# A change to a kernel

A Trainium2 kernel in raw Bass. Each change is traced through the code before it is run; then its result is given, and at the end why.

## The inputs

The reference program's inputs, by name, type and shape:

~~~text
x: float32 [4, 1024, 512]
ctx_1024: float32 [4, 64, 512]
mask_BxSxS2_bk0: bool [4, 1024, 64]
L0_attn_in_proj_w: float32 [2048, 512]
L0_attn_conv_w: float32 [1024, 128, 4]
L0_attn_conv_b: float32 [1024]
L0_attn_ln_g: float32 [1024]
L0_attn_ln_b: float32 [1024]
L0_attn_fc_w: float32 [512, 1024]
L0_attn_fc_b: float32 [512]
L0_attn_cproj_w: float32 [1024, 512]
L0_attn_cproj_b: float32 [1024]
L0_attn_out_w: float32 [512, 1024]
L0_xattn_Wq: float32 [512, 512]
L0_xattn_bq: float32 [512]
L0_xattn_Wk: float32 [512, 512]
L0_xattn_bk: float32 [512]
L0_xattn_Wv: float32 [512, 512]
L0_xattn_bv: float32 [512]
L0_xattn_Wo: float32 [512, 512]
L0_xattn_bo: float32 [512]
L0_ffn_Wg: float32 [512, 8]
L0_ffn_We: float32 [512, 512]
L0_ffn_be: float32 [512]
~~~

## The kernel

This version passes the check below. Parts that the changes do not touch are left out, as marked.

~~~python
from contextlib import ExitStack
import concourse.bass as bass
from concourse import mybir
ALU = mybir.AluOpType
ACT = mybir.ActivationFunctionType
AX = mybir.AxisListType
F32 = mybir.dt.float32
F16 = mybir.dt.float16
BF16 = mybir.dt.bfloat16
P = 128
B, S, D = 4, 1024, 512
I = 1024
MID = 512
TAPS, GROUPS = 4, 8
KEYS, HEADS = 64, 8
E = 8
CAP = B * S // E
EPS = 1e-5
TILE = 512
SUBS = TILE // P
HALVES = S // TILE
TILES = B * HALVES
KD = D // P
KI = I // P
HALO = TAPS - 1
BSUBS = S // P
NSUB = B * BSUBS
PAIRS = HEADS // 2
BIG = 1e30
W_SCALE = 2.0 ** 8
LN_SCALE = 2.0 ** 8
P_SCALE = 2.0 ** 6
H_SCALE = 2.0 ** 7
MID_SCALE = 2.0 ** 6
W2_SCALE = H_SCALE * W_SCALE / MID_SCALE
PROB_SCALE = 2.0 ** 12
def carry(dve, pad, *waits):
    for s, v in waits:
        at_least(dve, s, v)
    dve.memset(pad, 0.0)
def at_least(eng, sem, value):
    if isinstance(value, int) and value <= 0:
        return
    eng.wait_ge(sem, value)
def product3(pe, out, chunks, start=True, stop=True):
    last = len(chunks) - 1
    for n, (l_hi, l_lo, r_hi, r_lo) in enumerate(chunks):
        pe.matmul(out, l_hi, r_hi, start=start and n == 0, stop=False)
        pe.matmul(out, l_hi, r_lo, start=False, stop=False)
        mm = pe.matmul(out, l_lo, r_hi, start=False, stop=stop and n == last)
    return mm
# ... lines 52 to 54 left out
):
    x_v = x.rearrange("b (h s p) d -> b h p s d", h=HALVES, p=P)
    x1_dram = nc.dram_tensor("x1_scratch", (B * HALVES, P, SUBS, D), F32).ap()
    out_v = out.rearrange("b (s p) d -> (b s) p d", p=P)
    m_dram = nc.dram_tensor("m_scratch", (B, P, 2, KD, HEADS * KEYS), F16).ap()
    vw_dram = nc.dram_tensor("vw_scratch", (B, P, 2, PAIRS, D), F16).ap()
    top = ExitStack()
    with top:
        def sem(name):
            return top.enter_context(nc.semaphore(name))
        def sb_in(stack):
            return lambda name, shape, dt=F32: stack.enter_context(nc.sbuf_tensor(name, shape, dt))
        bank = [top.enter_context(nc.psum_tensor(f"bank{n}", [P, 512], F32)) for n in range(8)]
        sb = sb_in(top)
        ident = sb("ident", [P, P])
# ... lines 70 to 78 left out
        xT = sb("xT", [P, 2, KD, TILE], F16)
# ... lines 80 to 85 left out
        fc_w = conv_fc_w[:, 2 * GROUPS * TAPS * P:].rearrange("p (t k n) -> p t k n", t=2, k=KI)
# ... lines 87 to 91 left out
        out_w = mb("out_w", [P, 2, KI, D], F16)
        w2 = mb("w2", [P, 2, KD, D], F16)
        fc_g_row = mb("fc_g_row", [P, MID])
        fc_b_row = mb("fc_b_row", [P, MID])
        out_b_row = mb("out_b_row", [P, D])
# ... lines 97 to 119 left out
        OUT_BANK = [6, 7, 2, 3]
        FC_SQ = (H_SCALE * W_SCALE) ** 2
        XT_B, MT_B, ST_B = bank[4], bank[5], bank[7]
        def transpose_x(pe, t, s):
            pe.wait_ge(xn_done, SUBS * t + s + 1)
            at_least(pe, xt_lo, SUBS * t + s)
            for k in range(KD):
                tr = pe.transpose(XT_B[:, k * P:(k + 1) * P], xn[:, s, k * P:(k + 1) * P], ident[:, :])
            tr.then_inc(xt_tr, 1)
        def xt_hi_part(act, t, s):
            act.wait_ge(xt_tr, SUBS * t + s + 1)
            at_least(act, ipg, GROUPS * t)
            act.activation(xT[:, 0, :, s * P:(s + 1) * P],
                           XT_B[:, :].rearrange("p (k n) -> p k n", k=KD), ACT.Copy)\
               .then_inc(xt_hi, 1)
        def normalise_x(act, t, half, s):
            if s == 0:
                act.wait_ge(nb_done, t + 1)
                at_least(act, xt_tr, SUBS * t)
            act.activation(xn[:, s, :], xs[:, half, s, :], ACT.Identity, bias=nb[:, s:s + 1],
                           scale=rs[:, s:s + 1]).then_inc(xn_done, 1)
        def ln_stats(dve, t, half, s, b_use):
            if s == 0:
                dve.wait_ge(x_landed[half], 16 * (b_use + 1))
            dve.bn_stats(bn[:, s, :], xs[:, half, s, :]).then_inc(bn_done, 1)
        def ln_var(dve, t):
            carry(dve, pad_dve[:, :], (bn_done, SUBS * t + SUBS), (xn_done, SUBS * t))
            for s in range(SUBS):
                ins = dve.bn_aggr(mv[:, s, :], bn[:, s, :])
            ins.then_inc(mv_done, 1)
            dve.wait_ge(mv_done, t + 1)
            dve.tensor_scalar(nm[:, :], mv[:, :, 0], -1.0, None, ALU.mult).then_inc(nm_done, 1)
            dve.tensor_scalar(va[:, :], mv[:, :, 1], EPS, LN_SCALE ** -2, ALU.add, ALU.mult)\
               .then_inc(va_done, 1)
        def xt_lo_part(dve, t, s):
            dve.wait_ge(xt_hi, SUBS * t + s + 1)
            r = slice(s * P, (s + 1) * P)
            dve.tensor_tensor(xT[:, 1, :, r], XT_B[:, :].rearrange("p (k n) -> p k n", k=KD),
                              xT[:, 0, :, r], ALU.subtract).then_inc(xt_lo, 1)
        def ln_factors(pool, t):
            pool.wait_ge(va_done, t + 1)
            pool.wait_ge(nm_done, t + 1)
            pool.tensor_tensor(rs[:, :], va[:, :], mhalf[:, :], ALU.pow).then_inc(rs_done, 1)
            at_least(pool, rs_done, t + 1)
            pool.tensor_tensor(nb[:, :], nm[:, :], rs[:, :], ALU.mult).then_inc(nb_done, 1)
        def residual(pool, t, half):
            for s in range(SUBS):
                pool.wait_ge(xn_done, SUBS * t + s + 1)
                pool.tensor_tensor(xs[:, half, s, :], xs[:, half, s, :], out_b_row[:, :], ALU.add)\
                    .then_inc(resid_done, 1)
        prep = ExitStack()
        pb = sb_in(prep)
        raw0 = pb("raw0", [P, KD * 2 * I])
        raw1 = pb("raw1", [P, 4 * KD * D])
        kbd, vbd = [xs[:, h, :, :].rearrange("p c (b n) -> p c b n", b=B) for h in range(2)]
        ctx = xn[:, 0:2, :].rearrange("p s d -> p (s d)").rearrange("p (k n) -> p k n", k=KD)
        vw_stage = pb("vw_stage", [P, 2, 2, D], F16)
        vec_col = pb("vec_col", [P, 3 * KD])
        vec = pb("vec", [P, 4 * KI + 3 * KD])
        g256 = pb("g256", [P, KI])
        tri_f = xn[:, 2, 0:P]
        conv_bv, ln_gv, ln_bv, cproj_bv = [vec[:, n * KI:(n + 1) * KI] for n in range(4)]
# ... lines 182 to 184 left out
        raw_fc = raw0[:, KD * I:2 * KD * I].rearrange("p (k n) -> p k n", k=KI)
        wk_r, wv_r, wq_r, wo_r = [raw1[:, n * KD * D:(n + 1) * KD * D].rearrange("p (k n) -> p k n", k=KD)
                                  for n in range(4)]
        m_stage = [raw1[:, n * KD * D:(n + 1) * KD * D].bitcast(F16).rearrange(
            "p (b t n) -> p b t n", b=B, t=2) for n in range(2)]
        raw_out = raw1[:, 0:KI * D].rearrange("p (k n) -> p k n", k=KI)
        raw_cproj = raw1[:, KI * D:2 * KI * D].rearrange("p (k n) -> p k n", k=KI)
        names = ["small", "ctx", "wk", "wv", "wq", "wo", "in0", "in1", "conv", "fc", "outw", "cproj"]
        landed = {n: sem(f"landed_{n}") for n in names}
        SMALL = 12
        p_const = sem("p_const")
        p_job = sem("p_job")
        p_hi = sem("p_hi")
        p_evac = sem("p_evac")
        p_whi = sem("p_whi")
        p_wlo = sem("p_wlo")
        p_vec = sem("p_vec")
        m_stored = [sem(f"m_stored{n}") for n in range(2)]
        vw_stored = [sem(f"vw_stored{n}") for n in range(2)]
        K_JOB, V_JOB, HB_JOB, M_JOB = 0, KD, 2 * KD, 2 * KD + PAIRS
        FC_COL_JOB = M_JOB + KD * PAIRS
        VW_JOB = FC_COL_JOB + 1
        FC_ROW_JOB = VW_JOB + B * PAIRS
        OUT_COL_JOB = FC_ROW_JOB + 2
        OUT_ROW_JOB = OUT_COL_JOB + 2
        W2_JOBS = [OUT_COL_JOB + 1] + [OUT_ROW_JOB + m for m in range(1, KD)]
        JOBS = W2_JOBS[-1] + 1
        def job_bank(n):
            return bank[(n - JOBS) % 8]
        IN_N, CONV_N, FC_N, OUT_N = KD, 2, KI, 2
        FC_PIECE, CONV_PIECE = 0, FC_N
        OUT_PIECE, IN_PIECE = FC_N + CONV_N, FC_N + CONV_N + OUT_N
        PIECES = IN_PIECE + IN_N
# ... lines 218 to 231 left out
        def m_out(n):
            m, c = n // PAIRS, n % PAIRS
            return m_stage[m % 2][:, :, :, c * P:(c + 1) * P]
        def vw_out(n):
            return vw_stage[:, n % 2, :, :]
        def prep_over(eng):
            eng.wait_ge(p_evac, JOBS)
            eng.wait_ge(p_wlo, PIECES)
            for n in range(2):
                eng.wait_ge(vw_stored[n], 16 * B * PAIRS // 2)
        def prep_sp(sp):
            kn = "(k p) n -> p k n"
            sp.dma_start(ctx, ctxT.rearrange(kn, p=P)).then_inc(landed["ctx"], 16)
            sp.dma_start(wk_r, Wk.rearrange(kn, p=P)).then_inc(landed["wk"], 16)
            for n, v in enumerate([conv_b, ln_g, ln_b, cproj_b]):
                sp.dma_start(vec[:, n * KI:(n + 1) * KI], v).then_inc(landed["small"], 16)
            for n, v in enumerate([bq, bk, bv]):
                sp.dma_start(vec[:, 4 * KI + n * KD:4 * KI + (n + 1) * KD], v).then_inc(landed["small"], 16)
            sp.dma_start(ident[:, :], ident_in).then_inc(landed["small"], 16)
            sp.dma_start(tri_f, tri_in).then_inc(landed["small"], 16)
            sp.dma_start(prio[:, :], prio_in).then_inc(landed["small"], 16)
            sp.dma_start(masku[:, :, :], mask).then_inc(landed["small"], 16)
            sp.dma_start(fc_b_row[:, :], fc_b.partition_broadcast(P)).then_inc(landed["small"], 16)
            sp.dma_start(wv_r, Wv.rearrange(kn, p=P)).then_inc(landed["wv"], 16)
            sp.dma_start(wq_r, WqT.rearrange(kn, p=P)).then_inc(landed["wq"], 16)
            sp.dma_start(raw_fc, fc_wT.rearrange(kn, p=P)).then_inc(landed["fc"], 16)
            sp.dma_start(wo_r, Wo.rearrange(kn, p=P)).then_inc(landed["wo"], 16)
            sp.dma_start(raw_conv, conv_wT).then_inc(landed["conv"], 16)
            for m in range(KD):
                sp.wait_ge(p_evac, M_JOB + PAIRS * (m + 1))
                for b in range(B):
                    sp.dma_start(m_dram[b, :, :, m, :], m_stage[m % 2][:, b, :, :]).then_inc(m_stored[m % 2], 16)
            sp.dma_start(xs[:, 0, :, :], x_v[0, 0]).then_inc(x_landed[0], 16)
            sp.wait_ge(m_stored[0], 16 * B * KD // 2)
            sp.wait_ge(m_stored[1], 16 * B * KD // 2)
            sp.dma_start(raw_out, out_wT.rearrange(kn, p=P)).then_inc(landed["outw"], 16)
            for n in range(B * PAIRS):
                sp.wait_ge(p_evac, VW_JOB + n + 1)
                sp.dma_start(vw_dram[n // PAIRS, :, :, n % PAIRS, :], vw_out(n)).then_inc(vw_stored[n % 2], 16)
            sp.dma_start(raw_cproj, cproj_w.rearrange(kn, p=P)).then_inc(landed["cproj"], 16)
            sp.wait_ge(p_whi, OUT_PIECE)
            sp.wait_ge(p_wlo, OUT_PIECE)
            in_v = in_wT.rearrange(kn, p=P)
            for n in range(2):
                sp.dma_start(raw_in[:, 2 * n:2 * n + 2, :], in_v[:, 2 * n:2 * n + 2, :]).then_inc(landed[f"in{n}"], 16)
            sp.dma_start(xs[:, 1, :, :], x_v[0, 1]).then_inc(x_landed[1], 16)
        def prep_pool(pool):
            pool.memset(kbd, 0.0).then_inc(p_const, 1)
            pool.memset(vbd, 0.0).then_inc(p_const, 1)
            pool.memset(ones_b[:, :], 1.0).then_inc(p_const, 1)
            pool.memset(mhalf[:, :], -0.5).then_inc(p_const, 1)
            pool.memset(zero[:, :], 0.0).then_inc(p_const, 1)
            pool.wait_ge(p_const, 5)
            ln_factors(pool, 0)
        def prep_pe(pe):
            def slot(n):
                at_least(pe, p_evac, n - 7)
                return job_bank(n)
            def column_to_row(o, c0):
                for c in range(KD):
                    mm = pe.matmul(o[:, c * P:(c + 1) * P], vec_col[:, c0 + c:c0 + c + 1].to_broadcast([P, P]),
                                   ident[:, :], start=True, stop=True)
                return mm
            pe.wait_ge(landed["ctx"], 16)
            for job, name, w in ((K_JOB, "wk", wk_r), (V_JOB, "wv", wv_r)):
                pe.wait_ge(landed[name], 16)
                for m in range(KD):
                    o = slot(job + m)[:, 0:B * KEYS]
                    for k in range(KD):
                        mm = pe.matmul(o, w[:, k, m * P:(m + 1) * P], ctx[:, k, :],
                                       start=(k == 0), stop=(k == KD - 1))
                    mm.then_inc(p_job, 1)
            pe.wait_ge(p_evac, K_JOB + KD)
            for c in range(PAIRS):
                o = slot(HB_JOB + c)
                pe.matmul(o[:, :], bqv[:, c:c + 1].to_broadcast([P, P]), kbd[:, c, :, :].rearrange("p b n -> p (b n)"),
                          start=True, stop=True).then_inc(p_job, 1)
            pe.wait_ge(landed["wq"], 16)
            for m in range(KD):
                for c in range(PAIRS):
                    o = slot(M_JOB + PAIRS * m + c)
                    pe.matmul(o[:, :], wq_r[:, c, m * P:(m + 1) * P], kbd[:, c, :, :].rearrange("p b n -> p (b n)"),
                              start=True, stop=True).then_inc(p_job, 1)
            pe.wait_ge(landed["fc"], 16)
            gb = vec[:, KI:3 * KI].rearrange("p (v k) -> p k v", v=2)
            o = slot(FC_COL_JOB)
            for m in range(KD):
                for k in range(KI):
                    mm = pe.matmul(o[:, 2 * m:2 * m + 2], raw_fc[:, k, m * P:(m + 1) * P], gb[:, k, :],
                                   start=(k == 0), stop=(k == KI - 1))
            mm.then_inc(p_job, 1)
            pe.wait_ge(landed["wo"], 16)
            pe.wait_ge(p_evac, V_JOB + KD)
            for b in range(B):
                for c in range(PAIRS):
                    o = slot(VW_JOB + PAIRS * b + c)
                    pe.matmul(o[:, :], vbd[:, c, b, :], wo_r[:, c, :], start=True, stop=True).then_inc(p_job, 1)
            pe.wait_ge(p_evac, FC_COL_JOB + 1)
            for v in range(2):
                column_to_row(slot(FC_ROW_JOB + v), KD * v).then_inc(p_job, 1)
            pe.wait_ge(landed["outw"], 16)
            o = slot(OUT_COL_JOB)
            for m in range(KD):
                for k in range(KI):
                    mm = pe.matmul(o[:, m:m + 1], raw_out[:, k, m * P:(m + 1) * P], cproj_bv[:, k:k + 1],
                                   start=(k == 0), stop=(k == KI - 1))
            mm.then_inc(p_job, 1)
            pe.wait_ge(landed["cproj"], 16)
            for m in range(KD):
                o = slot(W2_JOBS[m])
                for k in range(KI):
                    if m == KD - 1 and k == KI // 2:
                        transpose_x(pe, 0, 2)
                    mm = pe.matmul(o[:, :], raw_cproj[:, k, m * P:(m + 1) * P], raw_out[:, k, :],
                                   start=(k == 0), stop=(k == KI - 1))
                mm.then_inc(p_job, 1)
                if m == 0:
                    pe.wait_ge(p_evac, OUT_COL_JOB + 1)
                    column_to_row(slot(OUT_ROW_JOB), 2 * KD).then_inc(p_job, 1)
                if m == 1:
                    pe.wait_ge(p_evac, OUT_ROW_JOB + 1)
                    transpose_x(pe, 0, 0)
                if m == 2:
                    transpose_x(pe, 0, 1)
            transpose_x(pe, 0, 3)
            pe.wait_ge(p_whi, PIECES)
            pe.wait_ge(p_wlo, PIECES)
        def prep_act(act):
            def split(n):
                hi, lo, raw, scale = piece(n)
                act.activation(hi, raw, ACT.Copy, scale=scale).then_inc(p_whi, 1)
            for m in range(KD):
                for c in range(PAIRS):
                    n = PAIRS * m + c
                    act.wait_ge(p_job, M_JOB + n + 1)
                    if m < 2:
                        act.wait_ge(p_evac, V_JOB + KD)
                    else:
                        act.wait_ge(m_stored[m % 2], 16 * B)
                    act.activation(m_out(n)[:, :, 0, :], job_bank(M_JOB + n)[:, :].rearrange("p (b n) -> p b n", b=B),
                                   ACT.Copy).then_inc(p_hi, 1)
                if m == 0:
                    act.wait_ge(landed["fc"], 16)
                    act.wait_ge(p_vec, 2)
                for k in (2 * m, 2 * m + 1):
                    split(FC_PIECE + k)
            for n in range(B * PAIRS):
                act.wait_ge(p_job, VW_JOB + n + 1)
                if n >= 2:
                    act.wait_ge(vw_stored[n % 2], 16 * (n // 2))
                act.activation(vw_out(n)[:, 0, :], job_bank(VW_JOB + n)[:, :],
                               ACT.Copy, scale=W_SCALE).then_inc(p_hi, 1)
                if n == 0:
                    act.wait_ge(landed["conv"], 16)
                if n in (0, 4):
                    split(CONV_PIECE + n // 4)
            act.wait_ge(landed["outw"], 16)
            for n in range(OUT_N):
                split(OUT_PIECE + n)
            for s in range(SUBS):
                normalise_x(act, 0, 0, s)
            for m in range(KD):
                if m >= 2:
                    xt_hi_part(act, 0, m - 2)
                if m == KD - 1:
                    act.wait_ge(landed["in1"], 16)
                    split(IN_PIECE + 2)
                    split(IN_PIECE + 3)
                    xt_hi_part(act, 0, 2)
                act.wait_ge(p_job, W2_JOBS[m] + 1)
                act.activation(w2[:, 0, m, :], job_bank(W2_JOBS[m])[:, :], ACT.Copy, scale=W2_SCALE).then_inc(p_hi, 1)
                if m == 1:
                    act.wait_ge(landed["in0"], 16)
                    split(IN_PIECE)
                    split(IN_PIECE + 1)
            xt_hi_part(act, 0, 3)
        def prep_dve(dve):
            def split(n):
                hi, lo, raw, scale = piece(n)
                dve.wait_ge(p_whi, n + 1)
                dve.scalar_tensor_tensor(lo, raw, scale, hi, ALU.mult, ALU.subtract).then_inc(p_wlo, 1)
            dve.memset(ones1[:, :], 1.0).then_inc(p_vec, 1)
            dve.wait_ge(landed["small"], 16 * SMALL)
            dve.tensor_scalar(g256[:, :], ln_gv, W_SCALE, None, ALU.mult).then_inc(p_vec, 1)
            dve.tensor_scalar(conv_bs[:, :], conv_bv, P_SCALE * W_SCALE, None, ALU.mult).then_inc(p_vec, 1)
            dve.tensor_copy(tri[:, :], tri_f).then_inc(p_vec, 1)
            for job, bd, bias, scale, const in ((K_JOB, kbd, bkv, 0.125 * W_SCALE, 1), (V_JOB, vbd, bvv, 1.0, 2)):
                dve.wait_ge(p_const, const)
                for m in range(KD):
                    dve.wait_ge(p_job, job + m + 1)
                    for q in range(2):
                        r = slice(64 * q, 64 * q + 64)
                        ins = dve.tensor_scalar(
                            bd[r, m, :, r], job_bank(job + m)[r, 0:B * KEYS].rearrange("p (b n) -> p b n", b=B),
                            bias[r, m:m + 1], scale, ALU.add, ALU.mult)
                    ins.then_inc(p_evac, 1)
            for c in range(PAIRS):
                dve.wait_ge(p_job, HB_JOB + c + 1)
                dve.tensor_scalar(hbias[:, :, c * P:(c + 1) * P],
                                  job_bank(HB_JOB + c)[:, :].rearrange("p (b n) -> p b n", b=B),
                                  1.0 / W_SCALE, None, ALU.mult).then_inc(p_evac, 1)
            for m in range(KD):
                for c in range(PAIRS):
                    n = PAIRS * m + c
                    dve.wait_ge(p_hi, n + 1)
                    dve.tensor_tensor(m_out(n)[:, :, 1, :], job_bank(M_JOB + n)[:, :].rearrange("p (b n) -> p b n", b=B),
                                      m_out(n)[:, :, 0, :], ALU.subtract).then_inc(p_evac, 1)
                for k in (2 * m, 2 * m + 1):
                    split(FC_PIECE + k)
            dve.wait_ge(p_job, FC_COL_JOB + 1)
            dve.tensor_copy(vec_col[:, 0:2 * KD].rearrange("p (v m) -> p m v", v=2),
                            job_bank(FC_COL_JOB)[:, 0:2 * KD].rearrange("p (m v) -> p m v", v=2)).then_inc(p_evac, 1)
            for n in range(B * PAIRS):
                dve.wait_ge(p_hi, KD * PAIRS + n + 1)
                dve.scalar_tensor_tensor(vw_out(n)[:, 1, :], job_bank(VW_JOB + n)[:, :], W_SCALE,
                                         vw_out(n)[:, 0, :], ALU.mult, ALU.subtract).then_inc(p_evac, 1)
                if n in (0, 4):
                    split(CONV_PIECE + n // 4)
            dve.wait_ge(p_job, FC_ROW_JOB + 1)
            dve.tensor_scalar(fc_g_row[:, :], job_bank(FC_ROW_JOB)[:, :], H_SCALE * W_SCALE, None, ALU.mult)\
               .then_inc(p_evac, 1)
            dve.wait_ge(p_job, FC_ROW_JOB + 2)
            dve.tensor_tensor(fc_b_row[:, :], job_bank(FC_ROW_JOB + 1)[:, :], fc_b_row[:, :], ALU.add)\
               .then_inc(p_evac, 1)
            for s in range(SUBS):
                ln_stats(dve, 0, 0, s, 0)
            ln_var(dve, 0)
            dve.wait_ge(p_job, OUT_COL_JOB + 1)
            dve.tensor_copy(vec_col[:, 2 * KD:3 * KD], job_bank(OUT_COL_JOB)[:, 0:KD]).then_inc(p_evac, 1)
            for n in range(OUT_N):
                split(OUT_PIECE + n)
            for m in range(KD):
                if m >= 2:
                    xt_lo_part(dve, 0, m - 2)
                if m == KD - 1:
                    split(IN_PIECE + 2)
                    split(IN_PIECE + 3)
                    xt_lo_part(dve, 0, 2)
                dve.wait_ge(p_hi, (KD + B) * PAIRS + m + 1)
                dve.scalar_tensor_tensor(w2[:, 1, m, :], job_bank(W2_JOBS[m])[:, :], W2_SCALE,
                                         w2[:, 0, m, :], ALU.mult, ALU.subtract).then_inc(p_evac, 1)
                if m == 0:
                    dve.wait_ge(p_job, OUT_ROW_JOB + 1)
                    dve.tensor_copy(out_b_row[:, :], job_bank(OUT_ROW_JOB)[:, :]).then_inc(p_evac, 1)
                if m == 1:
                    split(IN_PIECE)
                    split(IN_PIECE + 1)
# ... lines 479 to 500 left out
        def a_sp(sp):
            def tile(b, half, rows):
                t = HALVES * b + half
                sp.wait_ge(x1_done, SUBS * t + SUBS)
                sp.dma_start(x1_dram[t], x1o[:, :, :]).then_inc(x1_stored, 16)
                sp.dma_start(xs[:, half, :, :], rows).then_inc(x_landed[half], 16)
# ... lines 507 to 515 left out
            for n in range(B):
                if n == B // 2:
                    sp.wait_ge(fc_done, TILES * SUBS)
                sp.dma_start(vw_w[:, n], vw_dram[n]).then_inc(vw_landed[n], 16)
                if n + 1 < B:
                    sp.dma_start(m_w[:, n + 1], m_dram[n + 1]).then_inc(m_landed[n + 1], 16)
            tile(B - 1, 1, x1_dram[1])
        def a_pe(pe):
            def in_proj(t, g, gate_half):
# ... lines 525 to 534 left out
                product3(pe, o[:, :], [(in_w[:, 0, k, c:c + P], in_w[:, 1, k, c:c + P],
                                        xT[:, 0, k, :], xT[:, 1, k, :]) for k in range(KD)])\
                    .then_inc(ipg if gate_half else iph, 1)
            def conv(t, g):
                o = bank[2 + g % 2]
                if g < 2:
                    at_least(pe, x1_done, SUBS * t)
                else:
                    pe.wait_ge(h_done, GROUPS * t + g - 1)
                pe.wait_ge(p_halo, GROUPS * t + g + 1)
                pe.wait_ge(p_ready, GROUPS * t + g + 1)
                product3(pe, o[:, :], [(conv_w[:, 0, g, k, :], conv_w[:, 1, g, k, :],
                                        pp[:, g % 2, 0, k:k + TILE], pp[:, g % 2, 1, k:k + TILE])
                                       for k in range(TAPS)]).then_inc(conv_done, 1)
            def fc(t, s):
                if s == 0:
                    pe.wait_ge(p_lo_done, GROUPS * t + GROUPS)
# ... lines 552 to 556 left out
                for g in range(KI):
                    if s == 0:
                        pe.wait_ge(h_lo, GROUPS * t + g + 1)
                    mm = product3(pe, bank[s][:, :], [(hT[:, 0, g, r], hT[:, 1, g, r],
                                                       fc_w[:, 0, g, :], fc_w[:, 1, g, :])],
                                  start=(g == 0), stop=(g == KI - 1))
                mm.then_inc(fc_done, 1)
            def stats(t):
                pe.wait_ge(h_sum, GROUPS * t + GROUPS)
                pe.wait_ge(q_sum, GROUPS * t + GROUPS)
                for n, v in enumerate((hsum, qsum)):
                    for s in range(SUBS):
                        c = n * SUBS + s
                        mm = pe.matmul(ST_B[:, c:c + 1], v[:, s * P:(s + 1) * P], ones1[:, :],
                                       start=True, stop=True)
                mm.then_inc(stats_done, 1)
            def out_h(t, s):
                if s == 1:
                    pe.wait_ge(ln2_e2, t + 1)
                elif s >= 2:
                    pe.wait_ge(t_done, SUBS * t + s + 1)
                r = slice(s * P, (s + 1) * P)
                mm = product3(pe, bank[OUT_BANK[s]][:, :],
                              [(hT[:, 0, g, r], hT[:, 1, g, r], out_w[:, 0, g, :], out_w[:, 1, g, :])
                               for g in range(KI)], stop=False)
                if s == SUBS - 1:
                    mm.then_inc(h_used, 1)
            def transpose_m(t, s):
                pe.wait_ge(silu_done, SUBS * t + s + 1)
                pe.wait_ge(mt_lo, SUBS * t + s)
                for k in range(KD):
                    tr = pe.transpose(MT_B[:, k * P:(k + 1) * P], mm_s[:, s, k * P:(k + 1) * P], ident[:, :])
                tr.then_inc(mt_tr, 1)
            def out_m(t, s):
                pe.wait_ge(mt_lo, SUBS * t + s + 1)
                product3(pe, bank[OUT_BANK[s]][:, :],
                         [(mT[:, s % 2, 0, k, :], mT[:, s % 2, 1, k, :], w2[:, 0, k, :], w2[:, 1, k, :])
                          for k in range(KD)], start=False).then_inc(out_done, 1)
            def tile(b, half):
# ... lines 596 to 622 left out
                out_m(t, 3)
            pe.wait_ge(p_vec, 1)
            for half in range(HALVES):
                tile(0, half)
# ... lines 627 to 631 left out
        def a_act(act):
            def mt_hi_part(t, s):
                act.wait_ge(mt_tr, SUBS * t + s + 1)
                at_least(act, out_done, SUBS * t + max(s - 1, 0))
                act.activation(mT[:, s % 2, 0, :, :], MT_B[:, :].rearrange("p (k n) -> p k n", k=KD),
                               ACT.Copy, scale=MID_SCALE).then_inc(mt_hi, 1)
            def silu_m(t, s):
                act.wait_ge(u_done, SUBS * t + s + 1)
                at_least(act, mt_tr, SUBS * t)
                act.activation(mm_s[:, s, :], ub[:, s % 2, :], ACT.Silu).then_inc(silu_done, 1)
# ... lines 642 to 702 left out
            def h_part(t, g):
                n = GROUPS * t + g + 1
                before = GROUPS * t + max(g - 1, 0)
                dve.wait_ge(conv_done, n)
                dve.wait_ge(gate_done, n)
                at_least(dve, h_hi, before)
                at_least(dve, h_sq, before)
                at_least(dve, h_sum, before)
                dve.scalar_tensor_tensor(hh[:, g % 2, :], bank[2 + g % 2][:, :], conv_bs[:, g:g + 1],
                                         gate[:, g % 2, :], ALU.add, ALU.mult).then_inc(h_done, 1)
            def h_lo_part(t, g):
                dve.wait_ge(h_hi, GROUPS * t + g + 1)
                dve.scalar_tensor_tensor(hT[:, 1, g, :], hh[:, g % 2, :], H_SCALE / (P_SCALE * W_SCALE),
                                         hT[:, 0, g, :], ALU.mult, ALU.subtract).then_inc(h_lo, 1)
            def ln2_stats(t):
                dve.wait_ge(stats_done, t + 1)
                dve.tensor_scalar(mneg[:, :], ST_B[:, 0:SUBS], -1.0 / (P_SCALE * W_SCALE * I), None, ALU.mult)\
                   .then_inc(ln2_mneg, 1)
                dve.tensor_scalar(e2[:, :], ST_B[:, SUBS:2 * SUBS], FC_SQ / I, EPS * FC_SQ, ALU.mult, ALU.add)\
                   .then_inc(ln2_e2, 1)
                dve.wait_ge(ln2_mneg, t + 1)
                dve.scalar_tensor_tensor(msq[:, :], mneg[:, :], FC_SQ, mneg[:, :], ALU.mult, ALU.mult)\
                   .then_inc(ln2_msq, 1)
                dve.wait_ge(ln2_msq, t + 1)
                dve.wait_ge(ln2_e2, t + 1)
                dve.tensor_tensor(v2[:, :], e2[:, :], msq[:, :], ALU.subtract).then_inc(ln2_v, 1)
            def tu(t, s):
                n = SUBS * t + s + 1
                dve.wait_ge(fc_done, n)
                dve.scalar_tensor_tensor(tb[:, s % 2, :], fc_g_row[:, :], mneg[:, s:s + 1], bank[s][:, :],
                                         ALU.mult, ALU.add).then_inc(t_done, 1)
                if s == 0:
                    dve.wait_ge(ln2_r, t + 1)
                dve.wait_ge(t_done, n)
                at_least(dve, silu_done, SUBS * t + max(s - 1, 0))
                dve.scalar_tensor_tensor(ub[:, s % 2, :], tb[:, s % 2, :], r2[:, s:s + 1], fc_b_row[:, :],
                                         ALU.mult, ALU.add).then_inc(u_done, 1)
            def mt_lo_part(t, s):
                dve.wait_ge(mt_hi, SUBS * t + s + 1)
                dve.scalar_tensor_tensor(mT[:, s % 2, 1, :, :], MT_B[:, :].rearrange("p (k n) -> p k n", k=KD),
                                         MID_SCALE, mT[:, s % 2, 0, :, :], ALU.mult, ALU.subtract)\
                   .then_inc(mt_lo, 1)
            def x1_part(t, half, s):
                dve.wait_ge(out_done, SUBS * t + s + 1)
                if s == 0:
                    dve.wait_ge(resid_done, SUBS * t + SUBS)
                    at_least(dve, x1_stored, 16 * t)
                dve.scalar_tensor_tensor(x1o[:, s, :], bank[OUT_BANK[s]][:, :], 1.0 / (H_SCALE * W_SCALE),
                                         xs[:, half, s, :], ALU.mult, ALU.add).then_inc(x1_done, 1)
# ... lines 752 to 823 left out
        RING = BSUBS
# ... lines 825 to 853 left out
        S_SCALE = 1.0 / (LN_SCALE * W_SCALE)
        PV_SCALE = 1.0 / (PROB_SCALE * W_SCALE)
# ... lines 856 to 879 left out
        STEPS_TAIL = WE_AT
        def real(j):
            return not isinstance(j, int) or 0 <= j < NSUB
        AHEAD = SUBS
        def fresh(j):
            return not isinstance(j, int) or AHEAD <= j < NSUB
        def a_over(eng):
            eng.wait_ge(x1_done, TILES * SUBS)
        def steps(eng, body, loaded=lambda eng: None):
            for k in range(BSUBS):
                body(0, k, lambda d: k - d)
            loaded(eng)
            with eng.Fori(1, B) as b:
                for k in range(BSUBS):
                    body(b, k, lambda d: b * BSUBS + (k - d))
            for k in range(STEPS_TAIL):
                body(B, k, lambda d: NSUB + k - d)
# ... lines 897 to 902 left out
            def step(b, k, j):
                if not isinstance(b, int):
                    sp.wait_ge(out_stored[k], 16 * b)
                    sp.dma_start(xr[:, k, :], x1_dram[b * HALVES + k // SUBS, :, k % SUBS, :])\
                      .then_inc(x1_landed[k], 16)
                y = j(WE_AT)
                if real(y):
                    sp.wait_ge(y_done, y + 1)
                    slot = (k - WE_AT) % RING
                    yb = b if k >= WE_AT else b - 1
                    sp.dma_start(out_v[yb * BSUBS + slot], xr[:, slot, :]).then_inc(out_stored[slot], 16)
# ... lines 914 to 917 left out
            def transpose4(dst, src, done):
                for c in range(KD):
                    tr = pe.transpose(dst[:, c * P:(c + 1) * P], src[:, c * P:(c + 1) * P], ident[:, :])
                tr.then_inc(done, 1)
            def pairs(lhs, rhs, chunks):
                return [(lhs[:, 0, c, :], lhs[:, 1, c, :], rhs[:, 0, c, :], rhs[:, 1, c, :])
                        for c in range(chunks)]
            def batch_of(w, b):
                return w[:, b] if isinstance(b, int) else w[:, bass.ds(b, 1)].rearrange("p b t k n -> p (b t) k n")
# ... lines 927 to 978 left out
            def all_loaded(pe):
                for n in range(1, B):
                    pe.wait_ge(m_landed[n], 16)
                    pe.wait_ge(vw_landed[n], 16)
            steps(pe, step, all_loaded)
        def b_act(act):
            def split_weights():
                act.wait_ge(w_landed["we"], 16)
                act.activation(we_w[:, 0, :, :], we_raw[:, :, :], ACT.Copy, scale=W_SCALE).then_inc(c_hi, 1)
                act.wait_ge(w_landed["wg"], 16)
                act.activation(wg_w[:, 0, :, :], wg_raw[:, :, :], ACT.Copy, scale=W_SCALE).then_inc(c_hi, 1)
                act.wait_ge(w_landed["be"], 16)
                act.activation(be_hi[:, :], be_raw[:, :], ACT.Copy, scale=W_SCALE).then_inc(c_hi, 1)
            def normalise(n, q, src, xn, rs, nb, nb_done, tr, xn_done):
                act.wait_ge(nb_done, n + 1)
                at_least(act, tr, n - 1)
                act.activation(xn[:, q, :], src, ACT.Identity, bias=nb[:, q:q + 1], scale=rs[:, q:q + 1])\
                   .then_inc(xn_done, 1)
            def hi_part(n, tr, dst, src, done, scale=1.0):
                act.wait_ge(tr, n + 1)
                act.activation(dst, src[:, :].rearrange("p (k n) -> p k n", k=KD), ACT.Copy, scale=scale)\
                   .then_inc(done, 1)
# ... lines 1001 to 1031 left out
            def factors(n, q, va, nm, rs, nb, va_done, nm_done, rs_done, xn_done, nb_done):
                pool.wait_ge(va_done, n + 1)
                pool.wait_ge(nm_done, n + 1)
                at_least(pool, xn_done, n - 1)
                pool.tensor_tensor(rs[:, q:q + 1], va[:, q:q + 1], mhalf[:, 0:1], ALU.pow).then_inc(rs_done, 1)
                pool.wait_ge(rs_done, n + 1)
                pool.tensor_tensor(nb[:, q:q + 1], nm[:, q:q + 1], rs[:, q:q + 1], ALU.mult).then_inc(nb_done, 1)
# ... lines 1039 to 1092 left out
            def stats(n, q, src, bn_, mv, nm, va, bn_done, mv_done, nm_done, va_done, nb_done):
                dve.bn_stats(bn_[:, :], src).then_inc(bn_done, 1)
                carry(dve, pad_dve[:, :], (bn_done, n + 1))
                dve.bn_aggr(mv[:, q, :], bn_[:, :]).then_inc(mv_done, 1)
                dve.wait_ge(mv_done, n + 1)
                at_least(dve, nb_done, n - 1)
                dve.tensor_scalar(nm[:, q:q + 1], mv[:, q, 0:1], -1.0, None, ALU.mult).then_inc(nm_done, 1)
                dve.tensor_scalar(va[:, q:q + 1], mv[:, q, 1:2], EPS, LN_SCALE ** -2, ALU.add, ALU.mult)\
                   .then_inc(va_done, 1)
            def lo_part(n, hi, slot, src, done, scale=1.0):
                dve.wait_ge(hi, n + 1)
                dve.scalar_tensor_tensor(slot[:, 1], src[:, :].rearrange("p (k n) -> p k n", k=KD), scale,
                                         slot[:, 0], ALU.mult, ALU.subtract).then_inc(done, 1)
# ... lines 1106 to 1189 left out
            def _(sp):
                prep_sp(sp)
                a_sp(sp)
                b_sp(sp)
            @block.tensor
            def _(pe):
                prep_pe(pe)
                a_pe(pe)
                b_pe(pe)
            @block.scalar
            def _(act):
                prep_act(act)
                a_act(act)
                b_act(act)
            @block.vector
            def _(dve):
                prep_dve(dve)
                a_dve(dve)
                b_dve(dve)
            @block.gpsimd
            def _(pool):
                prep_pool(pool)
                a_pool(pool)
                b_pool(pool)
        phb.close()
def kernel(**inputs):
# ... lines 1216 to 1220 left out
    def columns(v):
        return v.reshape(-1, P).T
    conv = g["L0_attn_conv_w"].reshape(GROUPS, P, P, TAPS)
    layout = {
# ... lines 1225 to 1250 left out
        "prio": _np.tile(_np.arange(E, 0, -1, dtype=_np.float32), (P, 1)),
# ... lines 1252 to 1254 left out
    for name, a in layout.items():
        a = _np.ascontiguousarray(a)
        arrays[f"in_{name}_dram"] = a
        args.append(nc.dram_tensor(f"in_{name}_dram", a.shape, _mybir.dt.from_np(a.dtype), kind="ExternalInput").ap())
    args.append(nc.dram_tensor("out_0_dram", (B, S, D), F32, kind="ExternalOutput").ap())
# ... lines 1260 to 1263 left out
~~~

## The check

Each version is built for the chip and then run in the instruction-level simulator with its race detector on. The run must end, and the outputs must be finite and agree with the reference within bounds. A version can fail by a data race, a semaphore race, a deadlock, NaN or inf, wrong values, a read of memory that it has not written, or a refusal by the build. The simulator fills memory that was never written with NaN and refuses most reads of bytes that still belong to an earlier tile.

## Change 1, to the kernel above

~~~diff
--- before.py
+++ after.py
@@ -173,8 +173,10 @@
         raw1 = pb("raw1", [P, 4 * KD * D])
         kbd, vbd = [xs[:, h, :, :].rearrange("p c (b n) -> p c b n", b=B) for h in range(2)]
         ctx = xn[:, 0:2, :].rearrange("p s d -> p (s d)").rearrange("p (k n) -> p k n", k=KD)
-        vw_stage = pb("vw_stage", [P, 2, 2, D], F16)
-        vec_col = pb("vec_col", [P, 3 * KD])
+        VW_SLOTS = 4
+        vw_stage = xT[:, :, :, :].rearrange("p t k n -> p (t k) n").rearrange("p (s t) n -> p s t n", s=VW_SLOTS)
+        ones16 = pb("ones16", [P, P], F16)
+        cb16 = pb("cb16", [P, 2, KI], F16)
         vec = pb("vec", [P, 4 * KI + 3 * KD])
         g256 = pb("g256", [P, KI])
         tri_f = xn[:, 2, 0:P]
@@ -189,7 +191,7 @@
             "p (b t n) -> p b t n", b=B, t=2) for n in range(2)]
         raw_out = raw1[:, 0:KI * D].rearrange("p (k n) -> p k n", k=KI)
         raw_cproj = raw1[:, KI * D:2 * KI * D].rearrange("p (k n) -> p k n", k=KI)
-        names = ["small", "ctx", "wk", "wv", "wq", "wo", "in0", "in1", "conv", "fc", "outw", "cproj"]
+        names = ["small", "ctx0", "ctx1", "wk0", "wk1", "wv", "wq", "wo", "in0", "in1", "conv", "fc", "outw", "cproj"]
         landed = {n: sem(f"landed_{n}") for n in names}
         SMALL = 12
         p_const = sem("p_const")
@@ -199,16 +201,14 @@
         p_whi = sem("p_whi")
         p_wlo = sem("p_wlo")
         p_vec = sem("p_vec")
+        p_cb = sem("p_cb")
         m_stored = [sem(f"m_stored{n}") for n in range(2)]
-        vw_stored = [sem(f"vw_stored{n}") for n in range(2)]
+        vw_stored = [sem(f"vw_stored{n}") for n in range(VW_SLOTS)]
         K_JOB, V_JOB, HB_JOB, M_JOB = 0, KD, 2 * KD, 2 * KD + PAIRS
-        FC_COL_JOB = M_JOB + KD * PAIRS
-        VW_JOB = FC_COL_JOB + 1
-        FC_ROW_JOB = VW_JOB + B * PAIRS
-        OUT_COL_JOB = FC_ROW_JOB + 2
-        OUT_ROW_JOB = OUT_COL_JOB + 2
-        W2_JOBS = [OUT_COL_JOB + 1] + [OUT_ROW_JOB + m for m in range(1, KD)]
-        JOBS = W2_JOBS[-1] + 1
+        VW_JOB = M_JOB + KD * PAIRS
+        FC_B_JOB, FC_G_JOB, OUT_B_JOB = [VW_JOB + B * PAIRS + n for n in range(3)]
+        W2_JOB = OUT_B_JOB + 1
+        JOBS = W2_JOB + KD
         def job_bank(n):
             return bank[(n - JOBS) % 8]
         IN_N, CONV_N, FC_N, OUT_N = KD, 2, KI, 2
@@ -233,16 +233,16 @@
             m, c = n // PAIRS, n % PAIRS
             return m_stage[m % 2][:, :, :, c * P:(c + 1) * P]
         def vw_out(n):
-            return vw_stage[:, n % 2, :, :]
+            return vw_stage[:, n % VW_SLOTS, :, :]
         def prep_over(eng):
             eng.wait_ge(p_evac, JOBS)
             eng.wait_ge(p_wlo, PIECES)
-            for n in range(2):
-                eng.wait_ge(vw_stored[n], 16 * B * PAIRS // 2)
         def prep_sp(sp):
             kn = "(k p) n -> p k n"
-            sp.dma_start(ctx, ctxT.rearrange(kn, p=P)).then_inc(landed["ctx"], 16)
-            sp.dma_start(wk_r, Wk.rearrange(kn, p=P)).then_inc(landed["wk"], 16)
+            for n in range(2):
+                q = slice(2 * n, 2 * n + 2)
+                sp.dma_start(ctx[:, q, :], ctxT.rearrange(kn, p=P)[:, q, :]).then_inc(landed[f"ctx{n}"], 16)
+                sp.dma_start(wk_r[:, q, :], Wk.rearrange(kn, p=P)[:, q, :]).then_inc(landed[f"wk{n}"], 16)
             for n, v in enumerate([conv_b, ln_g, ln_b, cproj_b]):
                 sp.dma_start(vec[:, n * KI:(n + 1) * KI], v).then_inc(landed["small"], 16)
             for n, v in enumerate([bq, bk, bv]):
@@ -267,7 +267,7 @@
             sp.dma_start(raw_out, out_wT.rearrange(kn, p=P)).then_inc(landed["outw"], 16)
             for n in range(B * PAIRS):
                 sp.wait_ge(p_evac, VW_JOB + n + 1)
-                sp.dma_start(vw_dram[n // PAIRS, :, :, n % PAIRS, :], vw_out(n)).then_inc(vw_stored[n % 2], 16)
+                sp.dma_start(vw_dram[n // PAIRS, :, :, n % PAIRS, :], vw_out(n)).then_inc(vw_stored[n % VW_SLOTS], 16)
             sp.dma_start(raw_cproj, cproj_w.rearrange(kn, p=P)).then_inc(landed["cproj"], 16)
             sp.wait_ge(p_whi, OUT_PIECE)
             sp.wait_ge(p_wlo, OUT_PIECE)
@@ -281,26 +281,28 @@
             pool.memset(ones_b[:, :], 1.0).then_inc(p_const, 1)
             pool.memset(mhalf[:, :], -0.5).then_inc(p_const, 1)
             pool.memset(zero[:, :], 0.0).then_inc(p_const, 1)
-            pool.wait_ge(p_const, 5)
+            pool.memset(ones16[:, :], 1.0).then_inc(p_const, 1)
+            pool.wait_ge(p_const, 6)
             ln_factors(pool, 0)
         def prep_pe(pe):
             def slot(n):
                 at_least(pe, p_evac, n - 7)
                 return job_bank(n)
-            def column_to_row(o, c0):
-                for c in range(KD):
-                    mm = pe.matmul(o[:, c * P:(c + 1) * P], vec_col[:, c0 + c:c0 + c + 1].to_broadcast([P, P]),
-                                   ident[:, :], start=True, stop=True)
-                return mm
-            pe.wait_ge(landed["ctx"], 16)
-            for job, name, w in ((K_JOB, "wk", wk_r), (V_JOB, "wv", wv_r)):
-                pe.wait_ge(landed[name], 16)
+            for k in range(KD):
+                if k % 2 == 0:
+                    pe.wait_ge(landed[f"ctx{k // 2}"], 16)
+                    pe.wait_ge(landed[f"wk{k // 2}"], 16)
                 for m in range(KD):
-                    o = slot(job + m)[:, 0:B * KEYS]
-                    for k in range(KD):
-                        mm = pe.matmul(o, w[:, k, m * P:(m + 1) * P], ctx[:, k, :],
-                                       start=(k == 0), stop=(k == KD - 1))
-                    mm.then_inc(p_job, 1)
+                    mm = pe.matmul(slot(K_JOB + m)[:, 0:B * KEYS], wk_r[:, k, m * P:(m + 1) * P], ctx[:, k, :],
+                                   start=(k == 0), stop=(k == KD - 1))
+                    if k == KD - 1:
+                        mm.then_inc(p_job, 1)
+            pe.wait_ge(landed["wv"], 16)
+            for m in range(KD):
+                o = slot(V_JOB + m)[:, 0:B * KEYS]
+                for k in range(KD):
+                    mm = pe.matmul(o, wv_r[:, k, m * P:(m + 1) * P], ctx[:, k, :], start=(k == 0), stop=(k == KD - 1))
+                mm.then_inc(p_job, 1)
             pe.wait_ge(p_evac, K_JOB + KD)
             for c in range(PAIRS):
                 o = slot(HB_JOB + c)
@@ -312,44 +314,43 @@
                     o = slot(M_JOB + PAIRS * m + c)
                     pe.matmul(o[:, :], wq_r[:, c, m * P:(m + 1) * P], kbd[:, c, :, :].rearrange("p b n -> p (b n)"),
                               start=True, stop=True).then_inc(p_job, 1)
-            pe.wait_ge(landed["fc"], 16)
-            gb = vec[:, KI:3 * KI].rearrange("p (v k) -> p k v", v=2)
-            o = slot(FC_COL_JOB)
-            for m in range(KD):
-                for k in range(KI):
-                    mm = pe.matmul(o[:, 2 * m:2 * m + 2], raw_fc[:, k, m * P:(m + 1) * P], gb[:, k, :],
-                                   start=(k == 0), stop=(k == KI - 1))
-            mm.then_inc(p_job, 1)
             pe.wait_ge(landed["wo"], 16)
             pe.wait_ge(p_evac, V_JOB + KD)
             for b in range(B):
                 for c in range(PAIRS):
                     o = slot(VW_JOB + PAIRS * b + c)
                     pe.matmul(o[:, :], vbd[:, c, b, :], wo_r[:, c, :], start=True, stop=True).then_inc(p_job, 1)
-            pe.wait_ge(p_evac, FC_COL_JOB + 1)
-            for v in range(2):
-                column_to_row(slot(FC_ROW_JOB + v), KD * v).then_inc(p_job, 1)
+            pe.wait_ge(landed["fc"], 16)
+            o = slot(FC_B_JOB)
+            for k in range(KI):
+                mm = pe.matmul(o[:, :], ln_bv[:, k:k + 1].to_broadcast([P, P]), raw_fc[:, k, :],
+                               start=(k == 0), stop=(k == KI - 1))
+            mm.then_inc(p_job, 1)
+            pe.wait_ge(p_const, 6)
+            pe.wait_ge(p_wlo, FC_PIECE + FC_N)
+            o = slot(FC_G_JOB)
+            for k in range(KI):
+                for q in range(2):
+                    mm = pe.matmul(o[:, :], ones16[:, :], fc_w[:, q, k, :], start=(k + q == 0),
+                                   stop=(k == KI - 1 and q == 1))
+            mm.then_inc(p_job, 1)
+            pe.wait_ge(p_vec, 5)
+            pe.wait_ge(p_wlo, OUT_PIECE + OUT_N)
+            product3(pe, slot(OUT_B_JOB)[:, :],
+                     [(cb16[:, 0, k:k + 1].to_broadcast([P, P]), cb16[:, 1, k:k + 1].to_broadcast([P, P]),
+                       out_w[:, 0, k, :], out_w[:, 1, k, :]) for k in range(KI)]).then_inc(p_job, 1)
             pe.wait_ge(landed["outw"], 16)
-            o = slot(OUT_COL_JOB)
-            for m in range(KD):
-                for k in range(KI):
-                    mm = pe.matmul(o[:, m:m + 1], raw_out[:, k, m * P:(m + 1) * P], cproj_bv[:, k:k + 1],
-                                   start=(k == 0), stop=(k == KI - 1))
-            mm.then_inc(p_job, 1)
             pe.wait_ge(landed["cproj"], 16)
             for m in range(KD):
-                o = slot(W2_JOBS[m])
+                o = slot(W2_JOB + m)
                 for k in range(KI):
                     if m == KD - 1 and k == KI // 2:
                         transpose_x(pe, 0, 2)
                     mm = pe.matmul(o[:, :], raw_cproj[:, k, m * P:(m + 1) * P], raw_out[:, k, :],
                                    start=(k == 0), stop=(k == KI - 1))
                 mm.then_inc(p_job, 1)
-                if m == 0:
-                    pe.wait_ge(p_evac, OUT_COL_JOB + 1)
-                    column_to_row(slot(OUT_ROW_JOB), 2 * KD).then_inc(p_job, 1)
                 if m == 1:
-                    pe.wait_ge(p_evac, OUT_ROW_JOB + 1)
+                    pe.wait_ge(p_evac, W2_JOB + 1)
                     transpose_x(pe, 0, 0)
                 if m == 2:
                     transpose_x(pe, 0, 1)
@@ -377,19 +378,22 @@
                     split(FC_PIECE + k)
             for n in range(B * PAIRS):
                 act.wait_ge(p_job, VW_JOB + n + 1)
-                if n >= 2:
-                    act.wait_ge(vw_stored[n % 2], 16 * (n // 2))
+                if n >= VW_SLOTS:
+                    act.wait_ge(vw_stored[n % VW_SLOTS], 16 * (n // VW_SLOTS))
                 act.activation(vw_out(n)[:, 0, :], job_bank(VW_JOB + n)[:, :],
                                ACT.Copy, scale=W_SCALE).then_inc(p_hi, 1)
                 if n == 0:
                     act.wait_ge(landed["conv"], 16)
                 if n in (0, 4):
                     split(CONV_PIECE + n // 4)
+            act.activation(cb16[:, 0, :], cproj_bv, ACT.Copy, scale=W_SCALE).then_inc(p_cb, 1)
             act.wait_ge(landed["outw"], 16)
             for n in range(OUT_N):
                 split(OUT_PIECE + n)
             for s in range(SUBS):
                 normalise_x(act, 0, 0, s)
+            for n in range(VW_SLOTS):
+                act.wait_ge(vw_stored[n], 16 * B * PAIRS // VW_SLOTS)
             for m in range(KD):
                 if m >= 2:
                     xt_hi_part(act, 0, m - 2)
@@ -398,8 +402,8 @@
                     split(IN_PIECE + 2)
                     split(IN_PIECE + 3)
                     xt_hi_part(act, 0, 2)
-                act.wait_ge(p_job, W2_JOBS[m] + 1)
-                act.activation(w2[:, 0, m, :], job_bank(W2_JOBS[m])[:, :], ACT.Copy, scale=W2_SCALE).then_inc(p_hi, 1)
+                act.wait_ge(p_job, W2_JOB + m + 1)
+                act.activation(w2[:, 0, m, :], job_bank(W2_JOB + m)[:, :], ACT.Copy, scale=W2_SCALE).then_inc(p_hi, 1)
                 if m == 1:
                     act.wait_ge(landed["in0"], 16)
                     split(IN_PIECE)
@@ -438,28 +442,27 @@
                                       m_out(n)[:, :, 0, :], ALU.subtract).then_inc(p_evac, 1)
                 for k in (2 * m, 2 * m + 1):
                     split(FC_PIECE + k)
-            dve.wait_ge(p_job, FC_COL_JOB + 1)
-            dve.tensor_copy(vec_col[:, 0:2 * KD].rearrange("p (v m) -> p m v", v=2),
-                            job_bank(FC_COL_JOB)[:, 0:2 * KD].rearrange("p (m v) -> p m v", v=2)).then_inc(p_evac, 1)
             for n in range(B * PAIRS):
                 dve.wait_ge(p_hi, KD * PAIRS + n + 1)
                 dve.scalar_tensor_tensor(vw_out(n)[:, 1, :], job_bank(VW_JOB + n)[:, :], W_SCALE,
                                          vw_out(n)[:, 0, :], ALU.mult, ALU.subtract).then_inc(p_evac, 1)
                 if n in (0, 4):
                     split(CONV_PIECE + n // 4)
-            dve.wait_ge(p_job, FC_ROW_JOB + 1)
-            dve.tensor_scalar(fc_g_row[:, :], job_bank(FC_ROW_JOB)[:, :], H_SCALE * W_SCALE, None, ALU.mult)\
-               .then_inc(p_evac, 1)
-            dve.wait_ge(p_job, FC_ROW_JOB + 2)
-            dve.tensor_tensor(fc_b_row[:, :], job_bank(FC_ROW_JOB + 1)[:, :], fc_b_row[:, :], ALU.add)\
-               .then_inc(p_evac, 1)
+            dve.wait_ge(p_cb, 1)
+            dve.scalar_tensor_tensor(cb16[:, 1, :], cproj_bv, W_SCALE, cb16[:, 0, :], ALU.mult, ALU.subtract)\
+               .then_inc(p_vec, 1)
+            for n in range(OUT_N):
+                split(OUT_PIECE + n)
+            dve.wait_ge(p_job, FC_B_JOB + 1)
+            dve.tensor_tensor(fc_b_row[:, :], job_bank(FC_B_JOB)[:, :], fc_b_row[:, :], ALU.add).then_inc(p_evac, 1)
+            dve.wait_ge(p_job, FC_G_JOB + 1)
+            dve.tensor_scalar(fc_g_row[:, :], job_bank(FC_G_JOB)[:, :], H_SCALE, None, ALU.mult).then_inc(p_evac, 1)
             for s in range(SUBS):
                 ln_stats(dve, 0, 0, s, 0)
             ln_var(dve, 0)
-            dve.wait_ge(p_job, OUT_COL_JOB + 1)
-            dve.tensor_copy(vec_col[:, 2 * KD:3 * KD], job_bank(OUT_COL_JOB)[:, 0:KD]).then_inc(p_evac, 1)
-            for n in range(OUT_N):
-                split(OUT_PIECE + n)
+            dve.wait_ge(p_job, OUT_B_JOB + 1)
+            dve.tensor_scalar(out_b_row[:, :], job_bank(OUT_B_JOB)[:, :], 1.0 / W_SCALE ** 2, None, ALU.mult)\
+               .then_inc(p_evac, 1)
             for m in range(KD):
                 if m >= 2:
                     xt_lo_part(dve, 0, m - 2)
@@ -468,11 +471,8 @@
                     split(IN_PIECE + 3)
                     xt_lo_part(dve, 0, 2)
                 dve.wait_ge(p_hi, (KD + B) * PAIRS + m + 1)
-                dve.scalar_tensor_tensor(w2[:, 1, m, :], job_bank(W2_JOBS[m])[:, :], W2_SCALE,
+                dve.scalar_tensor_tensor(w2[:, 1, m, :], job_bank(W2_JOB + m)[:, :], W2_SCALE,
                                          w2[:, 0, m, :], ALU.mult, ALU.subtract).then_inc(p_evac, 1)
-                if m == 0:
-                    dve.wait_ge(p_job, OUT_ROW_JOB + 1)
-                    dve.tensor_copy(out_b_row[:, :], job_bank(OUT_ROW_JOB)[:, :]).then_inc(p_evac, 1)
                 if m == 1:
                     split(IN_PIECE)
                     split(IN_PIECE + 1)
~~~

### Trace

1. Hunks in order.
 - Buffers: `vw_stage` becomes a four-slot view of `xT`; `vec_col` goes; `ones16` and `cb16` (F16) arrive.
 - `names`: `ctx` and `wk` split in two. Semaphores: `p_cb` is new, and `vw_stored` has four members.
 - Job numbers: FC_COL, FC_ROW, OUT_COL and OUT_ROW are replaced by FC_B, FC_G, OUT_B. `vw_out` now uses modulo 4, and `prep_over` loses its `vw_stored` waits.
 - SP: split ctx/wk loads and four `vw_stored` indices. Pool: a sixth memset.
 - PE: K jobs run k-outer; FC_COL leaves its place before VW; FC_B, FC_G, OUT_B come after VW; the wait before `transpose_x(pe, 0, 0)` changes.
 - ACT: slot waits by 4, `cb16` hi, and `vw_stored` waits before the xT writes. DVE: `cb16` lo, OUT splits moved up, new evacuations.

2. Job numbers and banks. K 0–3, V 4–7, HB 8–11, M 12–27, VW 28–43, FC_B 44, FC_G 45, OUT_B 46, W2 47–50, JOBS 51. `bank[(n - JOBS) % 8]` gives K banks 5, 6, 7, 0; FC_B 1; FC_G 2; OUT_B 3; W2 4, 5, 6, 7. Does W2 job 47 in bank 4 collide with `XT_B = bank[4]`? `pe.wait_ge(p_evac, W2_JOB + 1)` waits for 48, and DVE evacuates in job order, so job 47 is read out before the first transpose. Later W2 jobs use banks 5, 6, 7. Closed by that wait.

3. K jobs interleaved. Four accumulation groups are open together. The Trainium skill's PSUM page says a first matmul clears bits over its whole 2 KiB bank in the quadrants it writes, so these groups, each with its own start on all 128 partitions, would break in a shared bank. Here m = 0..3 uses banks 5, 6, 7, 0, one group each. At k=0 the PE waits `ctx0` and `wk0`, at k=2 `ctx1` and `wk1`; chunks 0–1 and 2–3 are the ones those loads fill. V then reads all of ctx, already landed. Sound.

4. `vw_stage` on `xT`. [P, 2, 4, 512] F16 becomes eight rows of 512, then four slots of two: each slot is 2×512, matching the old slot. n=0..3 needs no wait; n=4 waits `vw_stored[0]` ≥ 16; n=15 waits `vw_stored[3]` ≥ 48, which is three earlier stores into slot 3. DVE's lo write follows `p_hi`, hence the same wait. ACT waits 16·16/4 = 64 on each slot before `xt_hi_part`, so xT is not overwritten before its stores finish; DVE's xT lo follows `xt_hi`. The waits dropped from `prep_over` are still implied: ACT's w2 hi comes after those 64-waits, DVE's W2 evacuation waits that `p_hi`, and `p_evac` JOBS follows.

5. `cb16` and `ones16`. ACT writes `cb16[:, 0]` after the VW loop; ACT had waited `p_vec` 2, which DVE raises only after `small` landed. DVE waits `p_cb` 1 and writes lo, the fifth `p_vec` (ones1, g256, conv_bs, tri, cb16). PE waits `p_vec` 5, so both halves are ordered. `ones16` is the sixth `p_const`, and PE waits 6. Broadcast stationary operands follow the form of `bqv[...].to_broadcast`, here in F16 against F16; FC_B is fp32 against fp32. Space falls: 288 bytes come, 4096 + 48 bytes go.

6. Deadlock question. FC_G waits `p_wlo` 8, made in the M loop on DVE. OUT_B waits `p_wlo` 12, and DVE makes pieces 10 and 11 before its FC_B evacuation; ACT makes their hi after `outw`, whose load waits only for m stores. slot(44), slot(45), slot(46) need `p_evac` 37, 38, 39, all VW evacuations. ACT's `normalise_x` waits Pool, which waits DVE's `ln_var`, after FC_G evacuation; FC_G needs nothing later. No cycle appears.

7. Values. fc_w is presumably scaled by `g256` (the `piece` lines are left out), so the FC_G sum carries W_SCALE and the factor H_SCALE matches the old H_SCALE·W_SCALE. OUT_B carries W_SCALE twice if `out_w` is scaled by W_SCALE, and is divided by W_SCALE². Consistent as far as printed lines go.

8. The moved read of `raw_fc`. FC_COL used to read `raw_fc` before the VW jobs; FC_B now reads it after job 43: `raw_fc[:, k, :]`, k = 0..7. `raw_fc = raw0[:, KD * I:2 * KD * I]`, floats 4096–8191. Who writes these bytes afterwards? SP loads `raw_in[:, 2 * n:2 * n + 2, :]` for n = 0, 1. The definition of `raw_in` is left out, but `in_wT` rearranges to four k chunks, with two I-wide halves selected by `gate_half` in the projection; 4·2048 floats equals the 8192 of `raw0`, whose size `KD * 2 * I` has that form. The wait for all FC and CONV pieces ahead of these loads agrees with raw_in lying over raw_fc and raw_conv. Then n=1 covers floats 4096–8191, exactly `raw_fc`.

9. What orders FC_B's read ahead of the in1 load? SP's last waits are `p_evac` VW_JOB + 16 = 44, then `p_whi` 10 and `p_wlo` 10. A `p_evac` of 44 covers jobs 0–43 only; FC_B is job 44 and its evacuation makes 45. Pieces 0–9 are ACT and DVE reads of raw_fc and raw_conv, with the CONV splits at n=0 and n=4 of the VW loop, and none depends on FC_B. The cproj load carries no wait of its own. In the old order FC_COL was job 28, so SP's first VW wait (30) already covered it; the shift lost that cover.

10. Could another chain close it? The `landed["fc"]` wait on PE orders the earlier write, not the later one. `p_wlo` 10 rests on `p_whi` 10, whose ACT side rests on `p_job` up to VW n=4, before FC_B. `vw_stored` waits are on ACT, not SP. No printed semaphore from FC_B reaches SP before the in1 issue. Queue time may make the matmuls finish first, but that is duration, not order.

11. Other buffers for the same hazard. `raw_out` lands on wk_r and wv_r, last read by jobs 3 and 7, and on stored m_stage. `raw_cproj` lands on wq_r and wo_r after `p_evac` 44, when the VW jobs are read out. `out_w` and `fc_w` are not reloaded in prep. `xs[:, 1]` over vbd also follows 44. These close.

12. Weighing. Everything else closes; the one open fault is the PE read of `raw_fc` in FC_B against SP's in1 DMA write into the same half of `raw0`, unordered on every schedule. The remaining doubt is the unprinted `raw_in` line. Forecast: the race detector reports a data race in SBUF there.

Verdict before the run: it fails with a data race (chance of passing: 7 in 100).

### Result

The version failed with a data race.

~~~text
RaceCondition: Single-core race (core 0)
WRITE(raw0) without proper synchronization with prior op READ(raw0) which is PE instruction #69, but this WRITE is only synchronized with PE instructions through #68. The current op is SDMA packets on HWDGE queue of SP (qSPDynamicHW) engines 0,1,2,3,4,5,6,7,8,9,10,11,12,13,14,15 (#57 on engine 0).
Prior Instruction I-490 :  PE Matmult wait:S[p_evac]>=37 out=[dt.float32@bank1_set:[[512, 128], [1, 512]]] in=[dt.float32@raw0_set+4096:[[8192, 128], [1, 512]], dt.float32@vec_set+16:[[44, 128], [0, 128]]] start_tensor_calc=True stop_tensor_calc=False tile_size=(128, 128) tile_position=(0, 0) 
Current Instruction I-133 :  SP DMACopy out=[dt.float32@raw0_set+4096:[[8192, 128], [2048, 2], [1, 2048]]] in=[dt.float32@in_in_wT_dram_set+524288:[[2048, 128], [262144, 2], [1, 2048]]] queue=qSPDynamicHW mode=Copy oob_is_err=True cce_op=AluOpType.bypass single_packet=False ant_dge_precooked=True  update:S[landed_in1]+=16
~~~

## Trying a fix

Steps 8 to 10 found this fault. PE #69, I-490, is FC_B reading `raw_fc` at raw0+4096 behind `p_evac` 37; I-133 is the in1 load over it, ordered only through PE #68. SP needs FC_B's own evacuation, count 45, before that load.

~~~diff
--- before.py
+++ after.py
@@ -272,4 +272,5 @@
             sp.wait_ge(p_whi, OUT_PIECE)
             sp.wait_ge(p_wlo, OUT_PIECE)
+            sp.wait_ge(p_evac, FC_B_JOB + 1)
             in_v = in_wT.rearrange(kn, p=P)
             for n in range(2):
~~~

DVE raises `p_evac` to 45 only after `p_job` 45, which FC_B's last matmul raises, so all eight reads precede in0 and in1. The wait adds no cycle: FC_B needs `fc`, and DVE needs pieces 10 and 11 from `outw`, both loaded earlier on SP. No space is added. The residual risk is a second fault hidden behind this one, in the scales or the xT slots; both trace as sound. Chance of passing: 88 in 100.

The patched version passed the check.

The pass confirms that the race is gone and that the wait closes no cycle; the patched version was not run on a chip. It cures the fault but adds more order than needed. `in0` covers the other half of `raw0`, floats 0–4095, which FC_B does not read, yet it now waits too, and both loads also wait for DVE's pieces 10 and 11 and FC_B's evacuation. The evacuation itself is not needed, though the try says so: a wait on SP for `p_job` 45, placed before the `in1` load alone, would order all eight reads. That gives up an overlap of `in0` with FC_B.

## Why change 1 failed

The deciding rule is from the message: a write needs order after every earlier read of the same bytes, and order through PE #68 stops one instruction short of FC_B's first read. Before the change, job 28 stood inside SP's first VW wait of 30. The Trainium skill's overview page calls unsynchronised access to the same memory a real hazard, so a chip could sum overwritten weights into `fc_b_row`; that was not run.

The trace in hindsight. The forecast was right. Steps 8 and 9 decided it. Step 8 inferred `raw_in` from left-out lines; the message's `raw0_set+4096` with `[2048, 2], [1, 2048]` confirms floats 4096–8191. Step 7 rested on the left-out `piece` lines for the scales; the patched version, which keeps those factors, settles the values within the check's bounds and also answers step 6's deadlock question. It likewise ran steps 3 and 4's interleaved groups and `vw_stage` on `xT`, and step 5's `cb16` and `ones16`, without complaint in the simulator. The trace named no second fault, and none showed.

To carry over. When a read of a staging buffer is moved behind later jobs, recount the waits of the DMA that reuses those bytes: a job-counter wait that covered the old position may stop just short of the new one.
